# A change to a kernel

A Trainium2 kernel in raw Bass. Each change is traced through the code before it is run; then its result is given, and at the end why.

## The inputs

The reference program's inputs, by name, type and shape:

~~~text
x: float32 [64, 64, 512]
cond_2048: float32 [64, 512]
L0_cond_W_emb: float32 [512, 1024]
L0_cond_b_emb: float32 [1024]
L0_cond_g_norm: float32 [512]
L0_cond_W_qkv: float32 [512, 1536]
L0_cond_g_q: float32 [32]
L0_cond_g_k: float32 [32]
L0_cond_W_out: float32 [512, 512]
L2_cond_W_ih: float32 [512, 1536]
L2_cond_W_hh: float32 [512, 1536]
L2_cond_b_ih: float32 [1536]
L2_cond_b_hh: float32 [1536]
L3_cond_coupling: float32 [512, 512]
L3_cond_bias: float32 [512]
~~~

## The kernel

This version passes the check below. Parts that the changes do not touch are left out, as marked.

~~~python
from contextlib import ExitStack
import concourse.bass as bass
from concourse import mybir
ALU = mybir.AluOpType
ACT = mybir.ActivationFunctionType
AX = mybir.AxisListType
F32 = mybir.dt.float32
F16 = mybir.dt.float16
I32 = mybir.dt.int32
WS = 64.0
PART = 128
EPS = 1e-6
HEADS = 16
DT, EPSILON, ALPHA, BETA, CLAMP = 0.01, 0.08, 0.7, 0.8, 20.0
HALF = DT / 2
BH, BF = BETA * HALF * EPSILON, BETA * DT * EPSILON
HHE = DT * DT * EPSILON / 6
E2_W = -HALF * HALF * EPSILON
E3_Q = -0.5 * (1 - DT * HALF * EPSILON)
E3_W = -0.5 * DT * HALF * EPSILON * (1 - BH)
E3_Q2 = -0.5 * DT * HALF * EPSILON
S_Q = -2 / 3 + HHE * (1 - BH)
S_W = -HHE * (1 - BH * (1 - BH))
S_Q2, S_Q3 = 1 / 3 + HHE * BH, 2 / 3 - HHE
P_ALL = DT * EPSILON / 6
P_W = P_ALL * (1 + 2 * (1 - BH) + 2 * (1 - BH * (1 - BH)) + 1 - BF * (1 - BH * (1 - BH)))
P_KEEP, P_SHIFT = 1 - BETA * P_W, ALPHA * P_W
P_Q = P_W + P_ALL * (-2 - 2 * (1 - BH) - 1 + BF * (1 - BH))
P_Q2, P_Q3, P_Q4 = P_ALL * (2 - 2 * BH + BF * BH), P_ALL * (2 - BF), P_ALL
class Pair:
    def __init__(self, n, half, u):
        self.n, self.half, self.u = n, half, u
        self.before = half - 1 if u == 0 else half
    def later(self, d, count):
        n = self.n + d
        return None if isinstance(n, int) and n >= count else n
def need(eng, sem, value):
    if isinstance(value, int) and value <= 0:
        return
    eng.wait_ge(sem, value)
def program(nc, x, cond, W_emb, b_emb, g_norm, W_qkv, g_q, g_k, W_out, W_ih, W_hh, b_ih, b_hh,
            coupling, bias, out, rows_dram):
    B, T, D = x.shape
    KC = D // PART
    G3 = W_ih.shape[1]
    DH = D // HEADS
    NPAIR = B // 2
    TOK = 2 * T
    assert TOK == PART and KC == 4 and B == 64 and T == 64
    with ExitStack() as ctx:
        def sb(name, shape, dt=F32, stack=ctx):
            return stack.enter_context(nc.sbuf_tensor(name, shape, dt))
        def sem(name, stack=ctx):
            return stack.enter_context(nc.semaphore(name))
        XR = sb("XR", [PART, T, KC, B])
        condT = sb("condT", [PART, KC, B])
        ident = sb("ident", [PART, PART])
        Wx = sb("Wx", [PART, 2, KC, G3], F16)
        later = dict(
            Wih=Wx, Whh=sb("Whh", [PART, 2, KC, G3], F16), Cp=sb("Cp", [PART, 2, KC, D], F16),
            seedRZ=sb("seedRZ", [PART, 2, KC, B]), seedN=sb("seedN", [PART, 2, KC, B]),
            biasT=sb("biasT", [PART, KC]), biasF=sb("biasF", [PART, KC, B]), alphas=sb("alphas", [PART, 1]), pshift=sb("pshift", [PART, 1]))
        with ExitStack() as attn:
            keep = dict(
                front=sb("front", [PART, 9, D], F32, attn), x_in=[sem(f"x_in{u}", attn) for u in range(2)],
                Wqkv=Wx, Wo=sb("Wo", [PART, 2, KC, D], F16, attn),
                modA=sb("modA", [PART, KC, B], F32, attn), modB=sb("modB", [PART, KC, B], F32, attn),
                WT=sb("WT", [PART, 2, KC, B], F32, attn), lidx=sb("lidx", [PART, 2, KC], F32, attn),
                gqk=sb("gqk", [PART, 1], F32, attn),
                Vbd=[sb(f"Vbd{u}", [PART, 2, 2, HEADS // 2, 64], F16, attn) for u in range(2)])
            with ExitStack() as s:
                setup(nc, s, XR, condT, ident, keep, later, cond, W_emb, b_emb, g_norm, W_qkv, g_q, g_k, b_ih, b_hh, bias, x, rows_dram)
            with ExitStack() as s:
                attention_and_sampling(nc, s, XR, ident, keep, later, x, rows_dram, W_out, coupling, W_hh, W_ih)
        with ExitStack() as s:
            recurrences(nc, s, XR, condT, later, out)
def setup(nc, ctx, XR, condT, ident, keep, later, cond, W_emb, b_emb, g_norm, W_qkv, g_q, g_k, b_ih, b_hh, bias, x, rows_dram):
    B, D = cond.shape
    KC = D // PART
    G3 = W_qkv.shape[1]
    DH = g_q.shape[0]
    Wqkv, modA, modB = keep["Wqkv"], keep["modA"], keep["modB"]
    WT, lidx, gqk, Vbd = keep["WT"], keep["lidx"], keep["gqk"], keep["Vbd"]
    seedRZ, seedN, biasT, alphas, pshift = (later[n] for n in ("seedRZ", "seedN", "biasT", "alphas", "pshift"))
    def sb(name, shape, dt=F32):
        return ctx.enter_context(nc.sbuf_tensor(name, shape, dt))
    def sem(name):
        return ctx.enter_context(nc.semaphore(name))
    room = XR[:, :, :, :].rearrange("p t c b -> p (t c b)")
    wq32 = room[:, 0:KC * G3].rearrange("p (c n) -> p c n", c=KC)
    we32 = room[:, KC * G3:KC * (G3 + 2 * D)].rearrange("p (c n) -> p c n", c=KC)
    bihT = sb("bihT", [PART, 3 * KC])
    bhhT = sb("bhhT", [PART, 3 * KC])
    brz = sb("brz", [PART, 2 * KC])
    condtok = sb("condtok", [B, D])
# ... lines 96 to 102 left out
    i0 = sb("i0", [B, D])
    i0h = sb("i0h", [B, D], F16)
    w1 = sb("w1", [B, D])
    psC = ctx.enter_context(nc.psum_tensor("psC", [PART, KC, B], F32))
    psW = ctx.enter_context(nc.psum_tensor("psW", [PART, KC, B], F32))
    psE = ctx.enter_context(nc.psum_tensor("psE", [PART, 2 * KC, B], F32))
# ... lines 109 to 111 left out
    rows_out = sem("rows_out")
    consts = sem("consts")
    grid_step = sem("grid_step")
    rows_ready, w1_ready = sem("rows_ready"), sem("w1_ready")
# ... lines 116 to 119 left out
    def _(sp):
        sp.dma_start(condtok[:, :], cond).then_inc(cond_in, 16)
        sp.dma_start(we32, W_emb.rearrange("(c p) n -> p c n", p=PART)).then_inc(wemb_in, 16)
        for c in range(KC):
            sp.dma_start(wq32[:, c, :], W_qkv[c * PART:(c + 1) * PART, :]).then_inc(wqkv_in[c], 16)
        for u in range(2):
            sp.dma_start(keep["front"][:, u, :], x[2 * u:2 * u + 2, :, :].rearrange("b t d -> (b t) d")).then_inc(keep["x_in"][u], 16)
        sp.wait_ge(rows_ready, 1)
        sp.dma_start(rows_dram, i0h[:, :]).then_inc(rows_out, 16)
        sp.wait_ge(rows_out, 16)
    @block.gpsimd
    def _(pool):
        nc.gpsimd.memset(ident[:, :], 0.0).then_inc(consts, 1)
        pool.wait_ge(consts, 1)
        nc.gpsimd.affine_select(out=ident[:, :], in_=ident[:, :], compare_op=ALU.not_equal, fill=1.0, base=0,
                                pattern=[[-1, PART]], channel_multiplier=1).then_inc(consts, 1)
        nc.gpsimd.iota(lidx[:, :, :], pattern=[[-1, 2], [PART, KC]], base=0, channel_multiplier=1,
                       allow_small_or_imprecise_dtypes=True).then_inc(consts, 1)
        for v in Vbd:
            nc.gpsimd.memset(v[:, :, :, :, :], 0.0).then_inc(consts, 1)
        nc.gpsimd.memset(alphas[:, :], ALPHA)
        nc.gpsimd.memset(pshift[:, :], P_SHIFT)
        with nc.allow_non_contiguous_dma("small vectors, laid along the partitions"):
            pool.dma_start(bemb[:, :], b_emb.rearrange("(c p) -> p c", p=PART)).then_inc(small_in, 16)
            pool.dma_start(gnorm[:, :], g_norm.rearrange("(c p) -> p c", p=PART)).then_inc(small_in, 16)
            for n, g in enumerate((g_q, g_k)):
                for q in range(PART // DH):
                    pool.dma_start(gq[q * DH:(q + 1) * DH, n:n + 1], g.rearrange("(p a) -> p a", a=1)).then_inc(small_in, 16)
            pool.dma_start(bihT[:, :], b_ih.rearrange("(c p) -> p c", p=PART)).then_inc(small_in, 16)
            pool.dma_start(bhhT[:, :], b_hh.rearrange("(c p) -> p c", p=PART)).then_inc(small_in, 16)
            pool.dma_start(biasT[:, :], bias.rearrange("(c p) -> p c", p=PART)).then_inc(small_in, 16)
    @block.scalar
    def _(act):
        act.wait_ge(cond_T, 1)
        nc.scalar.activation(condT[:, :, :], psC[:, :, :], ACT.Copy).then_inc(cond_kept, 1)
        for c in range(KC):
            act.wait_ge(wqkv_in[c], 16)
            nc.scalar.activation(Wqkv[:, 0, c, :], wq32[:, c, :], ACT.Copy, scale=WS).then_inc(hi_done, 1)
    @block.vector
    def _(dve):
# ... lines 160 to 172 left out
        dve.wait_ge(grid_step, 6)
        v.tensor_tensor(i0[:, :], ir[:, :], igt[:, :], ALU.subtract).then_inc(grid_step, 1)
        dve.wait_ge(grid_step, 7)
        v.tensor_copy(i0h[:, :], i0[:, :]).then_inc(rows_ready, 1)
        v.tensor_tensor(w1[:, :], ix[:, :], i0[:, :], ALU.subtract).then_inc(w1_ready, 1)
        dve.wait_ge(w1_T, 1)
        v.tensor_copy(WT[:, 1, :, :], psW[:, :, :])
        v.tensor_scalar(WT[:, 0, :, :], psW[:, :, :], -1.0, 1.0, ALU.mult, ALU.add)
        for c in range(KC):
            dve.wait_ge(hi_done, c + 1)
            v.scalar_tensor_tensor(out=Wqkv[:, 1, c, :], in0=wq32[:, c, :], scalar=WS, in1=Wqkv[:, 0, c, :],
                                   op0=ALU.mult, op1=ALU.subtract)
        dve.wait_ge(small_in, 16 * (5 + 2 * (PART // DH)))
        v.tensor_tensor(brz[:, :], bihT[:, 0:2 * KC], bhhT[:, 0:2 * KC], ALU.add).then_inc(brz_done, 1)
        v.tensor_scalar(seedN[:, 0, :, :], bhhT[:, 2 * KC:3 * KC].unsqueeze(2).broadcast_to([PART, KC, B]), WS, None, ALU.mult)
# ... lines 188 to 201 left out
    def _(pe):
        pe.wait_ge(consts, 2)
        pe.wait_ge(cond_in, 16)
        for c in range(KC):
# ... lines 206 to 214 left out
            for c in range(KC):
                last = nc.tensor.matmul(psE[:, m, :], we32[:, c, m * PART:(m + 1) * PART], condT[:, c, :],
                                        start=(c == 0), stop=(c == KC - 1))
        last.then_inc(emb_done, 1)
def attention_and_sampling(nc, ctx, XR, ident, keep, later, x, rows_dram, W_out, coupling, W_hh, W_ih):
    B, T, D = x.shape
    KC = D // PART
    G3 = W_ih.shape[1]
    DH = D // HEADS
    NP = B // 2
    Whh, Cp, Wih = later["Whh"], later["Cp"], later["Wih"]
    Wqkv, Wo, modA, modB = keep["Wqkv"], keep["Wo"], keep["modA"], keep["modB"]
    WT, lidx, gqk, Vbd = keep["WT"], keep["lidx"], keep["gqk"], keep["Vbd"]
    def sb(name, shape, dt=F32):
        return ctx.enter_context(nc.sbuf_tensor(name, shape, dt))
    def sem(name):
        return ctx.enter_context(nc.semaphore(name))
    front = keep["front"]
    xtok = [front[:, u, :] for u in range(2)]
    yt = [front[:, 2 + u, :] for u in range(2)]
    xa = front[:, 4, :].rearrange("p (c b t) -> p c b t", c=KC, b=2)
    sq = front[:, 5:7, :]
    xn = [front[:, 7 + u, :].bitcast(F16).rearrange("p (i c n) -> p i c n", i=2, c=KC) for u in range(2)]
    wih32 = [front[:, 3 * j:3 * j + 3, :].rearrange("p a n -> p (a n)") for j in range(3)]
    QK, X = slice(0, 2 * HEADS), slice(2 * HEADS, 2 * HEADS + 1)
    ss, ms, rs, rt = (sb(n, [PART, 2 * HEADS + 1]) for n in ("ss", "ms", "rs", "rt"))
    qn = sb("qn", [PART, 2, D])
    qkT = sb("qkT", [PART, 2, 2, KC, PART], F16)
    S = sb("S", [PART, HEADS, T])
    mx = sb("mx", [PART, 4, 4])
    den = sb("den", [PART, HEADS])
    rden = sb("rden", [PART, HEADS])
    PT = sb("PT", [PART, 2, HEADS // 2, PART], F16)
    oT = sb("oT", [PART, 2, KC, PART], F16)
    x1 = sb("x1", [PART, 2, KC, 2, T], F16)
    rows = [sb(f"rows{u}", [PART, D], F16) for u in range(2)]
    E = [sb(f"E{u}", [PART, 2, KC, D], F16) for u in range(2)]
    um = [sb(f"um{u}", [PART, 2, KC, T]) for u in range(2)]
    room = [E[u][:, :, :, :].rearrange("p t c n -> p (t c n)").bitcast(F32) for u in range(2)]
    wo32, cp32 = (r.rearrange("p (c n) -> p c n", c=KC) for r in room)
    def ps(name, shape):
        return ctx.enter_context(nc.psum_tensor(name, shape, F32))
    psQ = ps("psQ", [PART, 3, D])
    psS = ps("psS", [PART, 4, D])
    psO = ps("psO", [PART, KC, PART])
    psL = [psQ[:, b, :].rearrange("p (v c t) -> p v c t", v=2, c=KC) for b in range(2)]
    psP = psQ[:, 2, :].rearrange("p (c b t) -> p c b t", c=KC, b=2)
    def turned(j):
        return psS[:, j, :].rearrange("p (c n) -> p c n", c=KC)
    x_in = keep["x_in"]
    rows_in = [sem(f"rows_in{u}") for u in range(2)]
    ssx_done, ms_done, rs_step, y_done = sem("ssx_done"), sem("ms_done"), sem("rs_step"), sem("y_done")
    xy_T, xT_kept, xa_done, xb_done = sem("xy_T"), sem("xT_kept"), sem("xa_done"), sem("xb_done")
    xn_hi, xn_ready = sem("xn_hi"), sem("xn_ready")
    qkv_done, sq_done, ssq_done, qn_done = sem("qkv_done"), sem("sq_done"), sem("ssq_done"), sem("qn_done")
    v_hi, v_ready = sem("v_hi"), sem("v_ready")
    qk_T, qk_hi, qk_ready = sem("qk_T"), sem("qk_hi"), sem("qk_ready")
    sc_done, mx_done, sub_done, exp_done = sem("sc_done"), sem("mx_done"), sem("sub_done"), sem("exp_done")
    den_done, rden_done, p_done = sem("den_done"), sem("rden_done"), sem("p_done")
    p_T, pt_hi, pt_ready = sem("p_T"), sem("pt_hi"), sem("pt_ready")
    mix_done, o_hi, o_ready = sem("mix_done"), sem("o_hi"), sem("o_ready")
    proj_done, x1_done, x1_hi, x1_ready = sem("proj_done"), sem("x1_done"), sem("x1_hi"), sem("x1_ready")
    e_built, samp_done, um_done, us_done, x2_done = (sem(n) for n in ("e_built", "samp_done", "um_done", "us_done", "x2_done"))
    passed = sem("passed")
    room_in = [sem(f"room_in{u}") for u in range(2)]
    wo_plus, wo_hi, wo_lo, cT_done, cp_hi, cp_lo, whh_hi, whh_lo, wih_hi, wih_lo = (
        sem(n) for n in ("wo_plus", "wo_hi", "wo_lo", "cT_done", "cp_hi", "cp_lo", "whh_hi", "whh_lo", "wih_hi", "wih_lo"))
    scaled = sem("scaled")
    wih_in = [sem(f"wih_in{j}") for j in range(3)]
    block = ctx.enter_context(nc.Block())
    def turned_coupling(c):
        return (psS[:, 0, :], psS[:, 1, :], psO[:, :, :].rearrange("p c n -> p (c n)"), psQ[:, 2, :])[c]
    LOAD_WHH = {0: (0,), 1: (1, 2), 2: (3,)}
    FIRST, LAST = -2, NP + 3
    def run(eng, slot):
        def at(i):
            def pair(d):
                n = i + d
                return Pair(n, n // 2, n % 2) if 0 <= n < NP else None
            return pair
        for i in range(FIRST, LAST):
            slot(at(i), i)
    @block.sync
    def _(sp):
        def load_x(p):
            if isinstance(p.n, int) and p.n < 2:
                return
            need(sp, xy_T, p.n - 1)
            sp.dma_start(xtok[p.u][:, :], x_rows(p)).then_inc(x_in[p.u], 16)
        def x_rows(p):
            return x[bass.ds(p.n * 2, 2), :, :].rearrange("b t d -> (b t) d")
        def load_rows(p):
            for b in range(2):
                need(sp, e_built, p.n * 2 + b - 1)
                sp.dma_start(rows[b][:, :], rows_dram[bass.ds(p.n * 2 + b, 1), :].rearrange("a n -> (a n)")
                             .partition_broadcast(PART)).then_inc(rows_in[b], 16)
        def load_whh(c):
            if c == 0:
                sp.wait_ge(cT_done, KC)
            elif c == 1:
                sp.wait_ge(wo_lo, 1)
            else:
                sp.wait_ge(whh_lo, c - 1)
            sp.dma_start(room[1 - c % 2][:, 0:G3], W_hh[c * PART:(c + 1) * PART, :]).then_inc(room_in[1 - c % 2], 16)
        def load_wih(c):
            if c == 0:
                sp.wait_ge(qkv_done, NP * 3)
                sp.wait_ge(ssq_done, NP * 2)
                sp.wait_ge(xy_T, NP)
                sp.wait_ge(xn_ready, NP)
            if c == 3:
                sp.wait_ge(wih_lo, 1)
            sp.dma_start(wih32[c % 3], W_ih[c * PART:(c + 1) * PART, :]).then_inc(wih_in[c % 3], 16)
# ... lines 328 to 343 left out
    def _(pool):
        def settled():
            pool.sem_inc(passed, 1)
            return nc.gpsimd
        def low_w(w, c, w32, hi, done):
            pool.wait_ge(hi, c + 1)
            settled().tensor_tensor(w[:, 1, c, :], w32, w[:, 0, c, :], ALU.subtract).then_inc(done, 1)
        def add_taps(p, b):
            pool.wait_ge(um_done, p.n * 2 + b + 1)
            us = um[b][:, 0, :, :]
            settled().tensor_tensor(us, us, um[b][:, 1, :, :], ALU.add).then_inc(us_done, 1)
            pool.wait_ge(us_done, p.n * 2 + b + 1)
            r = XR[:, :, :, bass.ds(p.n * 2 + b, 1)].rearrange("p t c a -> p c (t a)")
            settled().tensor_tensor(r, r, us, ALU.add).then_inc(x2_done, 1)
        def norm_p(p):
            pool.wait_ge(rden_done, p.n + 1)
            settled().tensor_tensor(S[:, :, :], S[:, :, :], rden[:, :].unsqueeze(2).broadcast_to([PART, HEADS, T]), ALU.mult)\
                .then_inc(p_done, 1)
        def low_x1(p):
            pool.wait_ge(x1_hi, p.n * 2 + 2)
            need(pool, samp_done, p.n * 2)
            for b in range(2):
                last = settled().tensor_tensor(x1[:, 1, :, b, :], XR[:, :, :, bass.ds(p.n * 2 + b, 1)].rearrange("p t c a -> p c (t a)"),
                                       x1[:, 0, :, b, :], ALU.subtract)
            last.then_inc(x1_ready, 1)
        def shift_x(p):
            pool.wait_ge(xa_done, p.n + 1)
            settled().tensor_tensor(xa[:, :, :, :], xa[:, :, :, :],
                            modB[:, :, bass.ds(p.n * 2, 2)].unsqueeze(3).broadcast_to([PART, KC, 2, T]), ALU.add)\
                .then_inc(xb_done, 1)
        def low_x(p):
            pool.wait_ge(xn_hi, p.n + 1)
            settled().tensor_tensor(xn[p.u][:, 1, :, :], xa[:, :, :, :].rearrange("p c b t -> p c (b t)"), xn[p.u][:, 0, :, :],
                            ALU.subtract).then_inc(xn_ready, 1)
        def slot(pair, i):
            if p := pair(1):
# ... lines 380 to 394 left out
            if i == 0:
                pool.wait_ge(wo_hi, 1)
                settled().tensor_tensor(Wo[:, 1, :, :], wo32, Wo[:, 0, :, :], ALU.subtract).then_inc(wo_lo, 1)
                low_w(Whh, 0, room[1][:, 0:G3], whh_hi, whh_lo)
        run(pool, slot)
    @block.scalar
    def _(act):
        def a(out, in_, f=ACT.Copy, **k):
            return nc.scalar.activation(out, in_, f, **k)
        def squares_x(p):
            act.wait_ge(x_in[p.u], p.half * 16 + 16)
            need(act, ms_done, p.n)
            need(act, xy_T, p.n - 1)
            a(yt[p.u][:, :], xtok[p.u][:, :], ACT.Square, accum_out=ss[:, X]).then_inc(ssx_done, 1)
        def high_qk(p):
            act.wait_ge(qk_T, p.n + 1)
            need(act, sc_done, p.n)
            a(qkT[:, 0, 0, :, :], turned(0), scale=gqk[:, 0:1]).then_inc(qk_hi, 1)
            a(qkT[:, 0, 1, :, :], turned(1)).then_inc(qk_hi, 1)
        def high_whh(c):
            act.wait_ge(room_in[1 - c % 2], 32 if c < 2 else 48)
            w = room[1 - c % 2][:, 0:G3]
            a(w, w, scale=WS).then_inc(scaled, 1)
            act.wait_ge(scaled, c + 2)
            a(Whh[:, 0, c, :], w).then_inc(whh_hi, 1)
        def high_wih(c):
            act.wait_ge(wih_in[c % 3], 16 if c < 3 else 32)
            a(wih32[c % 3], wih32[c % 3], scale=WS).then_inc(scaled, 1)
            act.wait_ge(scaled, KC + c + 2)
            a(Wih[:, 0, c, :], wih32[c % 3]).then_inc(wih_hi, 1)
        def squares_qk(p, n):
            act.wait_ge(qkv_done, p.n * 3 + n + 1)
            need(act, ssq_done, p.n * 2 + n - 1)
            a(sq[:, n, :], psQ[:, n, :], ACT.Square).then_inc(sq_done, 1)
        def high_v(p):
            act.wait_ge(qkv_done, p.n * 3 + 3)
            need(act, mix_done, p.n - 1)
            for b in range(2):
                for r in range(2):
                    src = psQ[b * T:(b + 1) * T, 2, :].rearrange("p (j r d) -> p j r d", r=2, d=DH)[:, :, r, :]
                    a(Vbd[p.u][r * T:(r + 1) * T, b, 0, :, r * DH:(r + 1) * DH], src).then_inc(v_hi, 1)
        def high_p(p):
            act.wait_ge(p_T, p.n + 1)
            need(act, mix_done, p.n)
            for h in range(2):
                a(PT[:, 0, 4 * h:4 * h + 4, :].rearrange("p (r j) n -> p r (j n)", r=2), psS[:, 2 * h:2 * h + 2, 256:512])\
                    .then_inc(pt_hi, 1)
        def exps(p):
            act.wait_ge(sub_done, p.n + 1)
            a(S[:, :, :], S[:, :, :], ACT.Exp).then_inc(exp_done, 1)
        def high_o(p):
            act.wait_ge(mix_done, p.n + 1)
            need(act, proj_done, p.n)
            a(oT[:, 0, :, :], psO[:, :, :]).then_inc(o_hi, 1)
        def high_x1(p):
            act.wait_ge(x1_done, p.n * 2 + 2)
            need(act, samp_done, p.n * 2)
            for b in range(2):
                a(x1[:, 0, :, b, :], XR[:, :, :, bass.ds(p.n * 2 + b, 1)].rearrange("p t c a -> p c (t a)")).then_inc(x1_hi, 1)
        def keep_xT(p):
            act.wait_ge(xy_T, p.n + 1)
            for b in range(2):
                last = a(XR[:, :, :, bass.ds(p.n * 2 + b, 1)].rearrange("p t c a -> p c (t a)"),
                         psS[:, 2, :].rearrange("p (c b t) -> p c b t", c=KC, b=2)[:, :, b, :])
            last.then_inc(xT_kept, 1)
        def high_x(p):
            act.wait_ge(xb_done, p.n + 1)
            need(act, qkv_done, (p.n - 1) * 3)
            a(xn[p.u][:, 0, :, :], xa[:, :, :, :].rearrange("p c b t -> p c (b t)")).then_inc(xn_hi, 1)
# ... lines 464 to 509 left out
    def _(dve):
        v = nc.vector
        STEPS = 11
        LOWS = (4, 6)
        EARLY = 4
        def low_qk(p, n):
            dve.wait_ge(qk_hi, p.n * 2 + n + 1)
            need(dve, sc_done, p.n)
            if n == 0:
                v.scalar_tensor_tensor(out=qkT[:, 1, 0, :, :], in0=turned(0), scalar=gqk[:, 0:1],
                                       in1=qkT[:, 0, 0, :, :], op0=ALU.mult, op1=ALU.subtract)
            else:
                v.tensor_tensor(qkT[:, 1, 1, :, :], turned(1), qkT[:, 0, 1, :, :], ALU.subtract).then_inc(qk_ready, 1)
        def scale_x(p):
            dve.wait_ge(rs_step, p.n * STEPS + STEPS)
            dve.wait_ge(x_in[p.u], p.half * 16 + 16)
            need(dve, xy_T, p.n - 1)
            v.tensor_scalar(yt[p.u][:, :], xtok[p.u][:, :], rs[:, X], None, ALU.mult).then_inc(y_done, 1)
        def build_tap(p, b, k):
            if k == 0:
                dve.wait_ge(rows_in[b], p.n * 16 + 16)
                need(dve, samp_done, p.n * 2 + b - 1)
                if isinstance(p.n, int) and p.n == 0:
                    dve.wait_ge(whh_lo, KC)
            t, c = k // KC, k % KC
            e = v.tensor_scalar(E[b][:, t, c, :], rows[b][:, :], lidx[:, t, c:c + 1], None, ALU.is_equal)
            if k == 2 * KC - 1:
                e.then_inc(e_built, 1)
        def means(n, qk, x):
            if x:
                dve.wait_ge(ssx_done, x.n + 1)
                last = v.tensor_scalar(ms[:, X], ss[:, X], 1.0 / D, EPS, ALU.mult, ALU.add)
            if qk:
                dve.wait_ge(ssq_done, qk.n * 2 + 2)
                last = v.tensor_scalar(ms[:, QK], ss[:, QK], 1.0 / DH, EPS * WS * WS, ALU.mult, ALU.add)
            last.then_inc(ms_done, 1)
        def rsqrt_step(n, cols, k):
            m, r, t = ms[:, cols], rs[:, cols], rt[:, cols]
            if k == 0:
                dve.wait_ge(ms_done, n + 1)
                o = v.tensor_scalar(t.bitcast(I32), m.bitcast(I32), 1, None, ALU.logical_shift_right)
            else:
                dve.wait_ge(rs_step, n * STEPS + k)
                if k == 1:
# ... lines 554 to 556 left out
                elif k % 3 == 0:
                    o = v.scalar_tensor_tensor(out=t, in0=t, scalar=-0.5, in1=m, op0=ALU.mult, op1=ALU.mult)
                else:
                    o = v.scalar_tensor_tensor(out=r, in0=t, scalar=1.5, in1=r, op0=ALU.add, op1=ALU.mult)
            o.then_inc(rs_step, 1)
        def sums_qk(p, n):
            dve.wait_ge(sq_done, p.n * 2 + n + 1)
            v.tensor_reduce(ss[:, n * HEADS:(n + 1) * HEADS], sq[:, n, :].rearrange("p (h d) -> p h d", d=DH), AX.X, ALU.add)\
                .then_inc(ssq_done, 1)
        def scale_qk(p):
            dve.wait_ge(rs_step, p.n * STEPS + 3 * STEPS)
            need(dve, qk_T, p.n)
            for n in range(2):
                v.tensor_tensor(qn[:, n, :].rearrange("p (h d) -> p h d", d=DH), psQ[:, n, :].rearrange("p (h d) -> p h d", d=DH),
                                rs[:, n * HEADS:(n + 1) * HEADS].unsqueeze(2).broadcast_to([PART, HEADS, DH]), ALU.mult)\
                    .then_inc(qn_done, 1)
        def low_v(p):
            for b in range(2):
                for r in range(2):
                    dve.wait_ge(v_hi, p.n * 4 + 2 * b + 2)
                    src = psQ[b * T:(b + 1) * T, 2, :].rearrange("p (j r d) -> p j r d", r=2, d=DH)[:, :, r, :]
                    dst = Vbd[p.u][r * T:(r + 1) * T, b, :, :, r * DH:(r + 1) * DH]
                    last = v.tensor_tensor(dst[:, 1, :, :], src, dst[:, 0, :, :], ALU.subtract)
            last.then_inc(v_ready, 1)
        def low_p(p):
            for h in range(2):
                dve.wait_ge(pt_hi, p.n * 2 + h + 1)
                hi, lo = (PT[:, i, 4 * h:4 * h + 4, :].rearrange("p (r j) n -> p r (j n)", r=2) for i in range(2))
                last = v.tensor_tensor(lo, psS[:, 2 * h:2 * h + 2, 256:512], hi, ALU.subtract)
            last.then_inc(pt_ready, 1)
        def subtract_max(p):
            sc = psS[:, :, 0:256].rearrange("p r (c k) -> p r c k", c=4)
            dve.wait_ge(sc_done, p.n + 1)
            v.tensor_reduce(mx[:, :, :], sc, AX.X, ALU.max).then_inc(mx_done, 1)
            dve.wait_ge(mx_done, p.n + 1)
            need(dve, p_T, p.n)
            v.tensor_tensor(S[:, :, :].rearrange("p (c r) k -> p r c k", r=4), sc,
                            mx[:, :, :].unsqueeze(3).broadcast_to([PART, 4, 4, T]), ALU.subtract).then_inc(sub_done, 1)
        def weigh_taps(p, b):
            dve.wait_ge(samp_done, p.n * 2 + b + 1)
            need(dve, x2_done, p.n * 2 + b - 1)
            v.tensor_tensor(um[b][:, :, :, :].rearrange("p v c t -> p (v c) t"),
                            psL[b].rearrange("p v c t -> p (v c) t"),
                            WT[:, :, :, bass.ds(p.n * 2 + b, 1)].rearrange("p v c a -> p (v c) a").broadcast_to([PART, 2 * KC, T]),
                            ALU.mult).then_inc(um_done, 1)
        def sum_p(p):
            dve.wait_ge(exp_done, p.n + 1)
            v.tensor_reduce(den[:, :], S[:, :, :], AX.X, ALU.add).then_inc(den_done, 1)
            dve.wait_ge(den_done, p.n + 1)
            need(dve, p_done, p.n)
            v.reciprocal(rden[:, :], den[:, :]).then_inc(rden_done, 1)
        def low_o(p):
            dve.wait_ge(o_hi, p.n + 1)
            v.tensor_tensor(oT[:, 1, :, :], psO[:, :, :], oT[:, 0, :, :], ALU.subtract).then_inc(o_ready, 1)
        def residual(p):
            dve.wait_ge(proj_done, p.n + 1)
            dve.wait_ge(xT_kept, p.n + 1)
            for b in range(2):
                r = XR[:, :, :, bass.ds(p.n * 2 + b, 1)].rearrange("p t c a -> p c (t a)")
                v.scalar_tensor_tensor(out=r, in0=psP[:, :, b, :], scalar=1.0 / (WS * WS), in1=r,
                                       op0=ALU.mult, op1=ALU.add).then_inc(x1_done, 1)
        def modulate(p):
            dve.wait_ge(xy_T, p.n + 1)
            need(dve, xn_ready, p.n)
            v.tensor_tensor(xa[:, :, :, :], psS[:, 3, :].rearrange("p (c b t) -> p c b t", c=KC, b=2),
                            modA[:, :, bass.ds(p.n * 2, 2)].unsqueeze(3).broadcast_to([PART, KC, 2, T]), ALU.mult)\
                .then_inc(xa_done, 1)
        def slot(pair, i):
# ... lines 625 to 668 left out
            if i == -1:
                for c in range(KC):
                    dve.wait_ge(cp_hi, c + 1)
                    v.scalar_tensor_tensor(out=Cp[:, 1, c, :], in0=turned_coupling(c), scalar=WS, in1=Cp[:, 0, c, :],
                                           op0=ALU.mult, op1=ALU.subtract).then_inc(cp_lo, 1)
                dve.wait_ge(room_in[0], 16)
                for c in range(KC):
# ... lines 676 to 680 left out
    def _(pe):
        mm = nc.tensor.matmul
        TERMS = ((0, 0), (0, 1), (1, 0))
        def turn_qk(p):
            pe.wait_ge(qn_done, p.n * 2 + 2)
            need(pe, sub_done, p.n)
            need(pe, pt_ready, p.n)
            need(pe, qk_ready, p.n)
            for n in range(2):
                for c in range(KC):
                    last = nc.tensor.transpose(turned(n)[:, c, :], qn[:, n, c * PART:(c + 1) * PART], ident[:, :])
            last.then_inc(qk_T, 1)
# ... lines 693 to 711 left out
        def turn_p(p):
            pe.wait_ge(p_done, p.n + 1)
            need(pe, pt_ready, p.n)
            late = p.later(3, NP)
            if late is not None:
                need(pe, xT_kept, late + 1)
                need(pe, xa_done, late + 1)
            for j in range(HEADS // 2):
                o = psS[:, j // 2, 256 + (j % 2) * PART:256 + (j % 2 + 1) * PART]
                last = nc.tensor.transpose(o, S[:, 2 * j:2 * j + 2, :].rearrange("p h k -> p (h k)"), ident[:, :])
            last.then_inc(p_T, 1)
        def scores(p):
            pe.wait_ge(qk_ready, p.n + 1)
            late = p.later(2, NP)
            if late is not None:
                need(pe, xT_kept, late + 1)
                need(pe, xa_done, late + 1)
            need(pe, sub_done, p.n)
            need(pe, pt_ready, p.n)
            for c in range(4):
                for b in range(2):
                    for t, (i, j) in enumerate(TERMS):
                        for r in range(4):
                            rows_ = slice(r * DH, (r + 1) * DH)
                            last = mm(psS[b * T:(b + 1) * T, r, c * T:(c + 1) * T],
                                      qkT[rows_, i, 0, c, b * T:(b + 1) * T], qkT[rows_, j, 1, c, b * T:(b + 1) * T],
                                      start=(t == 0), stop=(t == 2))
            last.then_inc(sc_done, 1)
        def sample(p, b):
            pe.wait_ge(e_built, p.n * 2 + b + 1)
            pe.wait_ge(x1_ready, p.n + 1)
            late = p.later(3, NP)
            need(pe, qn_done, NP * 2 if late is None else late * 2 + b + 1)
            need(pe, um_done, p.n * 2 + b - 1)
            o = psL[b]
            for t in range(2):
                for m in range(KC):
                    for c in range(KC):
                        for i in range(2):
                            last = mm(o[:, t, m, :], E[b][:, t, c, m * PART:(m + 1) * PART], x1[:, i, c, b, :],
                                      start=(c == 0 and i == 0), stop=(c == KC - 1 and i == 1))
            last.then_inc(samp_done, 1)
        def mix(p):
            pe.wait_ge(pt_ready, p.n + 1)
            pe.wait_ge(v_ready, p.n + 1)
            need(pe, o_ready, p.n)
            for j in range(HEADS // 2):
                for b in range(2):
                    for t, (i, k) in enumerate(TERMS):
                        last = mm(psO[(j % 2) * 64:(j % 2 + 1) * 64, j // 2, b * T:(b + 1) * T],
                                  Vbd[p.u][:, b, i, j, :], PT[:, k, j, b * T:(b + 1) * T], start=(t == 0), stop=(t == 2))
            last.then_inc(mix_done, 1)
        def proj(p):
            pe.wait_ge(o_ready, p.n + 1)
            late = p.later(2, NP)
            if late is not None:
                need(pe, v_ready, late + 1)
            need(pe, x1_done, p.n * 2)
            for m in range(KC):
                for c in range(KC):
                    for t, (i, j) in enumerate(TERMS):
                        last = mm(psP[:, m, :, :].rearrange("p b t -> p (b t)"), Wo[:, i, c, m * PART:(m + 1) * PART], oT[:, j, c, :],
                                  start=(c == 0 and t == 0), stop=(c == KC - 1 and t == 2))
            last.then_inc(proj_done, 1)
        def turn_x(p):
            pe.wait_ge(y_done, p.n + 1)
            pe.wait_ge(x_in[p.u], p.half * 16 + 16)
            need(pe, sub_done, p.n - 2)
            need(pe, pt_ready, p.n - 3)
            need(pe, xT_kept, p.n)
            need(pe, xa_done, p.n)
            for n, src in ((2, xtok[p.u]), (3, yt[p.u])):
                for c in range(KC):
                    last = nc.tensor.transpose(turned(n)[:, c, :], src[:, c * PART:(c + 1) * PART], ident[:, :])
            last.then_inc(xy_T, 1)
        def slot(pair, i):
# ... lines 788 to 819 left out
def recurrences(nc, ctx, XR, condT, later, out):
    B, T, D = out.shape
    KC = D // PART
    G3 = 3 * D
    GC = G3 // PART
    def sb(name, shape, dt=F32):
        return ctx.enter_context(nc.sbuf_tensor(name, shape, dt))
    def sem(name):
        return ctx.enter_context(nc.semaphore(name))
# ... lines 829 to 831 left out
    def two(name, shape, dt=F32):
        return [sb(f"{name}{u}", shape, dt) for u in range(2)]
    F = [PART, KC, B]
# ... lines 835 to 845 left out
    def bank(name):
        return ctx.enter_context(nc.psum_tensor(name.replace("ps", "ps_"), [PART, 2, KC, B], F32))
    psRZ, psN, psF, psT, psQ, psH, psE, psS = (bank(n) for n in ("psRZ", "psN", "psF", "psT", "psQ", "psH", "psE", "psS"))
# ... lines 849 to 851 left out
    SQ, SP = psS[:, 0, :, :], psS[:, 1, :, :]
# ... lines 853 to 855 left out
    S = {n: sem("s_" + n) for n in names.split()}
    out_sent = [sem(f"out_sent{u}") for u in range(2)]
    block = ctx.enter_context(nc.Block())
    def run(eng, first, step):
        first()
        for t in range(T):
            step(Pair(t, t // 2, t % 2))
    def has(t, d):
        return t.n + d < T
    def xr(n):
        return XR[:, bass.ds(n, 1), :, :].rearrange("p a c b -> p (a c b)")
    def flat(ap):
        return ap.rearrange("p c b -> p (c b)")
    def both(ap):
        return ap.rearrange("p v c b -> p (v c b)")
    @block.tensor
    def _(pe):
        mm = nc.tensor.matmul
        TERMS = ((0, 0), (0, 1), (1, 0))
        def gate_products(W_, src, part, gates):
            for g in gates:
                o = psRZ[:, g // KC, g % KC, :] if g < 2 * KC else psN[:, part, g - 2 * KC, :]
                for c in range(KC):
                    for i, j in TERMS:
                        last = mm(o, W_[:, i, c, g * PART:(g + 1) * PART], src[:, j, c, :], start=False, stop=False, skip_group_check=True)
            return last
        def gi_front(n):
            pe.wait_ge(S["xs_ready"], n + 1)
            pe.wait_ge(S["seeded_rz"], n + 1)
            gate_products(Wih, xs, 1, range(0, GC // 2))
        def gi_back(n):
            gate_products(Wih, xs, 1, range(GC // 2, 2 * KC))
            pe.wait_ge(S["seeded_n"], n + 1)
            gate_products(Wih, xs, 1, range(2 * KC, GC)).then_inc(S["gi_done"], 1)
        def gh_front(n):
            pe.wait_ge(S["hs_ready"], n + 1)
            gate_products(Whh, hs, 0, range(0, GC // 2))
        def gh_back(n):
            gate_products(Whh, hs, 0, range(GC // 2, 2 * KC)).then_inc(S["rz_done"], 1)
            gate_products(Whh, hs, 0, range(2 * KC, GC)).then_inc(S["gn_done"], 1)
# ... lines 896 to 908 left out
        def first():
            for ps in (psRZ, psN):
                mm(both(ps), Cp[:, 0, 0, 0:PART], Cp[:, 0, 0, :], start=True, stop=True).then_inc(S["marked"], 1)
            for n in range(2):
                gi_front(n)
                gi_back(n)
                gh_front(n)
                gh_back(n)
# ... lines 917 to 932 left out
        def a(out, in_, f=ACT.Copy, **k):
            return nc.scalar.activation(out, in_, f, **k)
        def high_xs(n):
            need(act, S["gi_done"], n)
            act.sem_inc(S["act_passed"], 1)
            a(xs[:, 0, :, :].rearrange("p c b -> p (c b)"), xr(n)).then_inc(S["xs_hi"], 1)
        def seed_rz(n):
            need(act, S["sig_done"], n)
            a(both(psRZ), both(seedRZ)).then_inc(S["seeded_rz"], 1)
        def seed_n(n):
            need(act, S["bn_done"], n)
            a(both(psN), both(seedN)).then_inc(S["seeded_n"], 1)
        def sigmoids(n):
            act.wait_ge(S["rz_done"], n + 1)
            need(act, S["an_done"], n)
            need(act, S["zd_done"], n)
            a(both(rz), both(psRZ), ACT.Sigmoid, scale=1.0 / WS).then_inc(S["sig_done"], 1)
        def tanh_n(n):
            act.wait_ge(S["bn_done"], n + 1)
            need(act, S["h_done"], n)
            a(nn, bn[:, :, :], ACT.Tanh, scale=1.0 / WS).then_inc(S["nn_done"], 1)
        def high_h(n):
            act.wait_ge(S["h_done"], n + 1)
            need(act, S["gn_done"], n + 1)
            a(hs[:, 0, :, :], Hf[:, :, :]).then_inc(S["hs_hi"], 1)
        def of_p(n):
            act.wait_ge(S["P_done"], n + 1)
            need(act, S["W_done"], n)
            a(Zp[:, :, :], P[:, :, :], ACT.Identity, scale=-BETA, bias=alphas[:, 0:1]).then_inc(S["Z_done"], 1)
            a(PA, P[:, :, :], ACT.Identity, scale=P_KEEP, bias=pshift[:, 0:1]).then_inc(S["PA_done"], 1)
        def state(t, s):
            if s:
                act.wait_ge(S["q_done"], t.n * 3 + s)
            else:
                act.wait_ge(S["Q_done"], t.n + 1)
            return (qs[s - 1] if s else Qs[t.u]), (2.0 if s == 3 else 1.0)
        def tanhs(t, s):
            q, k = state(t, s)
            a(ts_[:, 0, :, :], q[:, :, :], ACT.Tanh, scale=k).then_inc(S["ts_hi"], 1)
            need(act, S["ts_ready"], t.n * 4 + s)
            a(th, q[:, :, :], ACT.Tanh, scale=k).then_inc(S["th_done"], 1)
        def square(t, s):
            q, k = state(t, s)
            need(act, S["w_done"], t.n * 4 + s)
            a(sq, q[:, :, :], ACT.Square, scale=k).then_inc(S["sq_done"], 1)
# ... lines 978 to 1018 left out
    def _(dve):
        v = nc.vector
        def stt(out, in0, scalar, in1, op1=ALU.add):
            return v.scalar_tensor_tensor(out=flat(out), in0=flat(in0), scalar=scalar, in1=flat(in1), op0=ALU.mult, op1=op1)
        def gate_a(n):
            dve.wait_ge(S["sig_done"], n + 1)
            dve.wait_ge(S["gn_done"], n + 1)
            v.tensor_tensor(an[:, :, :], psN[:, 0, :, :], rz[:, 0, :, :], ALU.mult).then_inc(S["an_done"], 1)
        def gate_b(n):
            dve.wait_ge(S["an_done"], n + 1)
            need(dve, S["nn_done"], n)
            v.tensor_tensor(bn[:, :, :], psN[:, 1, :, :], an[:, :, :], ALU.add).then_inc(S["bn_done"], 1)
        def apart(n, old):
            dve.wait_ge(S["nn_done"], n + 1)
            need(dve, S["zd_done"], n)
            v.tensor_tensor(dn[:, :, :], old[:, :, :], nn, ALU.subtract).then_inc(S["d_done"], 1)
        def new_h(n):
            dve.wait_ge(S["zd_done"], n + 1)
            need(dve, S["X3_done"], n)
            need(dve, S["hs_ready"], n + 1)
            v.tensor_tensor(Hf[:, :, :], nn, en[:, :, :], ALU.add).then_inc(S["h_done"], 1)
        def low_t(t, s):
            dve.wait_ge(S["th_done"], t.n * 4 + s + 1)
            v.tensor_tensor(ts_[:, 1, :, :], th, ts_[:, 0, :, :], ALU.subtract).then_inc(S["ts_ready"], 1)
        def cubic(t, s, q):
            dve.wait_ge(S["sq_done"], t.n * 4 + s + 1)
            v.scalar_tensor_tensor(out=flat(ws[:, :, :]), in0=flat(sq), scalar=-3.0 - (6 / DT if s == 3 else 0.0), in1=flat(q[:, :, :]),
                                   op0=ALU.add, op1=ALU.mult).then_inc(S["w_done"], 1)
        def rest(t, s, base, k=-HALF / 3):
            dve.wait_ge(S["w_done"], t.n * 4 + s + 1)
            stt(rs, ws, k, base).then_inc(S["r_done"], 1)
        def add_f(t, s, q, k=HALF / WS):
            dve.wait_ge(S["r_done"], t.n * 4 + s + 1)
            dve.wait_ge(S["f_done"], t.n * 4 + s + 1)
            return stt(q, psF[:, s % 2, :, :], k, rs)
        def turn_out(n, u, half):
            dve.wait_ge(S["ob_done"], n + 1)
            need(dve, out_sent[u], half * (8 * 16))
            v.transpose(flat(ot[u]), flat(ob[u])).then_inc(S["ot_done"], 1)
        def first():
            gate_a(0)
            gate_b(0)
            apart(0, condT)
            new_h(0)
# ... lines 1063 to 1135 left out
    def _(pool):
        def settled():
            pool.sem_inc(S["passed"], 1)
            return nc.gpsimd
        def tt(out, in0, in1, op=ALU.add):
            return settled().tensor_tensor(flat(out), flat(in0), flat(in1), op)
        def low_xs(n):
            pool.wait_ge(S["xs_hi"], n + 1)
            settled().tensor_tensor(xs[:, 1, :, :].rearrange("p c b -> p (c b)"), xr(n), xs[:, 0, :, :].rearrange("p c b -> p (c b)"),
                            ALU.subtract).then_inc(S["xs_ready"], 1)
        def low_h(n, src):
            pool.wait_ge(S["hs_hi"], n + 1)
            tt(hs[:, 1, :, :], src, hs[:, 0, :, :], ALU.subtract).then_inc(S["hs_ready"], 1)
        def stream(n, u):
            pool.wait_ge(S["h_done"], n + 1)
            need(pool, S["ob_done"], n - 1)
            need(pool, S["X3b_done"], n - 1)
            settled().tensor_tensor(flat(X3[u]), xr(n), flat(Hf), ALU.add).then_inc(S["X3_done"], 1)
        def with_bias(n, u):
            pool.wait_ge(S["X3_done"], n + 1)
            need(pool, S["V_done"], n)
            tt(X3b, X3[u], biasF).then_inc(S["X3b_done"], 1)
        def part_z(n):
            pool.wait_ge(S["sig_done"], n + 1)
            pool.wait_ge(S["d_done"], n + 1)
            need(pool, S["h_done"], n)
            tt(en, rz[:, 1, :, :], dn, ALU.mult).then_inc(S["zd_done"], 1)
        def less_p(n):
            pool.wait_ge(S["P_done"], n + 1)
            pool.wait_ge(S["X3b_done"], n + 1)
            need(pool, S["E1_done"], n)
            tt(V, X3b, P, ALU.subtract).then_inc(S["V_done"], 1)
        def drift(n, u):
            pool.wait_ge(S["Q_done"], n + 1)
            pool.wait_ge(S["Z_done"], n + 1)
            tt(W, Qs[u], Zp).then_inc(S["W_done"], 1)
        def add_q(n, u):
            pool.wait_ge(S["Q_done"], n + 2)
            need(pool, S["ot_done"], n - 1)
            tt(ob[u], X3[u], Qs[1 - u]).then_inc(S["ob_done"], 1)
        def first():
            settled().tensor_copy(flat(P), flat(condT)).then_inc(S["P_done"], 1)
            low_xs(0)
            low_h(0, condT)
            low_xs(1)
            part_z(0)
            stream(0, 0)
            low_h(1, Hf)
            with_bias(0, 0)
            less_p(0)
            low_xs(2)
# ... lines 1187 to 1205 left out
    def _(sp):
        def step(t):
            sp.wait_ge(S["ot_done"], t.n + 1)
            for q in range(4):
                for h in range(2):
                    dst = out[h * 32:(h + 1) * 32, bass.ds(t.n, 1), :].rearrange("b a (c q f) -> b (a c) q f", q=4, f=32)[:, :, q, :]
                    src = ot[t.u][q * 32:(q + 1) * 32, :, :].rearrange("p c (h f) -> p c h f", h=2)[:, :, h, :]
                    sp.dma_start(dst, src).then_inc(out_sent[t.u], 16)
        run(sp, lambda: None, step)
        for s in out_sent:
            sp.wait_ge(s, (T // 2) * 8 * 16)
_INS = ["x", "cond_2048", "L0_cond_W_emb", "L0_cond_b_emb", "L0_cond_g_norm", "L0_cond_W_qkv", "L0_cond_g_q", "L0_cond_g_k",
        "L0_cond_W_out", "L2_cond_W_ih", "L2_cond_W_hh", "L2_cond_b_ih", "L2_cond_b_hh", "L3_cond_coupling", "L3_cond_bias"]
def kernel(**inputs):
# ... lines 1220 to 1224 left out
    for name in _INS:
        a = np.ascontiguousarray(inputs[name])
        arrays[f"in_{name}"] = a
        args.append(nc.dram_tensor(f"in_{name}", a.shape, mybir.dt.from_np(a.dtype), kind="ExternalInput").ap())
    shape = inputs["x"].shape
    out = nc.dram_tensor("out", shape, F32, kind="ExternalOutput").ap()
    rows = nc.dram_tensor("rows_dram", (shape[0], shape[2]), F16, kind="Internal").ap()
# ... lines 1232 to 1235 left out
~~~

## The check

Each version is built for the chip and then run in the instruction-level simulator with its race detector on. The run must end, and the outputs must be finite and agree with the reference within bounds. A version can fail by a data race, a semaphore race, a deadlock, NaN or inf, wrong values, a read of memory that it has not written, or a refusal by the build. The simulator fills memory that was never written with NaN and refuses most reads of bytes that still belong to an earlier tile.

## Change 1, to the kernel above

~~~diff
--- before.py
+++ after.py
@@ -67,7 +67,7 @@
                 modA=sb("modA", [PART, KC, B], F32, attn), modB=sb("modB", [PART, KC, B], F32, attn),
                 WT=sb("WT", [PART, 2, KC, B], F32, attn), lidx=sb("lidx", [PART, 2, KC], F32, attn),
                 gqk=sb("gqk", [PART, 1], F32, attn),
-                Vbd=[sb(f"Vbd{u}", [PART, 2, 2, HEADS // 2, 64], F16, attn) for u in range(2)])
+                Vt=[sb(f"Vt{u}", [PART, 2, D], F16, attn) for u in range(2)])
             with ExitStack() as s:
                 setup(nc, s, XR, condT, ident, keep, later, cond, W_emb, b_emb, g_norm, W_qkv, g_q, g_k, b_ih, b_hh, bias, x, rows_dram)
             with ExitStack() as s:
@@ -80,7 +80,7 @@
     G3 = W_qkv.shape[1]
     DH = g_q.shape[0]
     Wqkv, modA, modB = keep["Wqkv"], keep["modA"], keep["modB"]
-    WT, lidx, gqk, Vbd = keep["WT"], keep["lidx"], keep["gqk"], keep["Vbd"]
+    WT, lidx, gqk, Vt = keep["WT"], keep["lidx"], keep["gqk"], keep["Vt"]
     seedRZ, seedN, biasT, alphas, pshift = (later[n] for n in ("seedRZ", "seedN", "biasT", "alphas", "pshift"))
     def sb(name, shape, dt=F32):
         return ctx.enter_context(nc.sbuf_tensor(name, shape, dt))
@@ -135,8 +135,6 @@
                                 pattern=[[-1, PART]], channel_multiplier=1).then_inc(consts, 1)
         nc.gpsimd.iota(lidx[:, :, :], pattern=[[-1, 2], [PART, KC]], base=0, channel_multiplier=1,
                        allow_small_or_imprecise_dtypes=True).then_inc(consts, 1)
-        for v in Vbd:
-            nc.gpsimd.memset(v[:, :, :, :, :], 0.0).then_inc(consts, 1)
         nc.gpsimd.memset(alphas[:, :], ALPHA)
         nc.gpsimd.memset(pshift[:, :], P_SHIFT)
         with nc.allow_non_contiguous_dma("small vectors, laid along the partitions"):
@@ -224,7 +222,7 @@
     NP = B // 2
     Whh, Cp, Wih = later["Whh"], later["Cp"], later["Wih"]
     Wqkv, Wo, modA, modB = keep["Wqkv"], keep["Wo"], keep["modA"], keep["modB"]
-    WT, lidx, gqk, Vbd = keep["WT"], keep["lidx"], keep["gqk"], keep["Vbd"]
+    WT, lidx, gqk, Vt = keep["WT"], keep["lidx"], keep["gqk"], keep["Vt"]
     def sb(name, shape, dt=F32):
         return ctx.enter_context(nc.sbuf_tensor(name, shape, dt))
     def sem(name):
@@ -272,7 +270,7 @@
     sc_done, mx_done, sub_done, exp_done = sem("sc_done"), sem("mx_done"), sem("sub_done"), sem("exp_done")
     den_done, rden_done, p_done = sem("den_done"), sem("rden_done"), sem("p_done")
     p_T, pt_hi, pt_ready = sem("p_T"), sem("pt_hi"), sem("pt_ready")
-    mix_done, o_hi, o_ready = sem("mix_done"), sem("o_hi"), sem("o_ready")
+    mix0_done, mix_done, o_hi, o_ready = sem("mix0_done"), sem("mix_done"), sem("o_hi"), sem("o_ready")
     proj_done, x1_done, x1_hi, x1_ready = sem("proj_done"), sem("x1_done"), sem("x1_hi"), sem("x1_ready")
     e_built, samp_done, um_done, us_done, x2_done = (sem(n) for n in ("e_built", "samp_done", "um_done", "us_done", "x2_done"))
     passed = sem("passed")
@@ -429,10 +427,7 @@
         def high_v(p):
             act.wait_ge(qkv_done, p.n * 3 + 3)
             need(act, mix_done, p.n - 1)
-            for b in range(2):
-                for r in range(2):
-                    src = psQ[b * T:(b + 1) * T, 2, :].rearrange("p (j r d) -> p j r d", r=2, d=DH)[:, :, r, :]
-                    a(Vbd[p.u][r * T:(r + 1) * T, b, 0, :, r * DH:(r + 1) * DH], src).then_inc(v_hi, 1)
+            a(Vt[p.u][:, 0, :], psQ[:, 2, :]).then_inc(v_hi, 1)
         def high_p(p):
             act.wait_ge(p_T, p.n + 1)
             need(act, mix_done, p.n)
@@ -571,13 +566,8 @@
                                 rs[:, n * HEADS:(n + 1) * HEADS].unsqueeze(2).broadcast_to([PART, HEADS, DH]), ALU.mult)\
                     .then_inc(qn_done, 1)
         def low_v(p):
-            for b in range(2):
-                for r in range(2):
-                    dve.wait_ge(v_hi, p.n * 4 + 2 * b + 2)
-                    src = psQ[b * T:(b + 1) * T, 2, :].rearrange("p (j r d) -> p j r d", r=2, d=DH)[:, :, r, :]
-                    dst = Vbd[p.u][r * T:(r + 1) * T, b, :, :, r * DH:(r + 1) * DH]
-                    last = v.tensor_tensor(dst[:, 1, :, :], src, dst[:, 0, :, :], ALU.subtract)
-            last.then_inc(v_ready, 1)
+            dve.wait_ge(v_hi, p.n + 1)
+            v.tensor_tensor(Vt[p.u][:, 1, :], psQ[:, 2, :], Vt[p.u][:, 0, :], ALU.subtract).then_inc(v_ready, 1)
         def low_p(p):
             for h in range(2):
                 dve.wait_ge(pt_hi, p.n * 2 + h + 1)
@@ -733,7 +723,7 @@
                     for t, (i, j) in enumerate(TERMS):
                         for r in range(4):
                             rows_ = slice(r * DH, (r + 1) * DH)
-                            last = mm(psS[b * T:(b + 1) * T, r, c * T:(c + 1) * T],
+                            last = mm(psS[(r % 2) * T:(r % 2 + 1) * T, r // 2 * 2 + b, c * T:(c + 1) * T],
                                       qkT[rows_, i, 0, c, b * T:(b + 1) * T], qkT[rows_, j, 1, c, b * T:(b + 1) * T],
                                       start=(t == 0), stop=(t == 2))
             last.then_inc(sc_done, 1)
@@ -755,12 +745,18 @@
             pe.wait_ge(pt_ready, p.n + 1)
             pe.wait_ge(v_ready, p.n + 1)
             need(pe, o_ready, p.n)
-            for j in range(HEADS // 2):
-                for b in range(2):
+            for b in range(2):
+                rows_ = slice(b * T, (b + 1) * T)
+                if b == 1:
+                    pe.wait_ge(mix0_done, p.n + 1)
+                for c in range(KC):
                     for t, (i, k) in enumerate(TERMS):
-                        last = mm(psO[(j % 2) * 64:(j % 2 + 1) * 64, j // 2, b * T:(b + 1) * T],
-                                  Vbd[p.u][:, b, i, j, :], PT[:, k, j, b * T:(b + 1) * T], start=(t == 0), stop=(t == 2))
-            last.then_inc(mix_done, 1)
+                        for r in range(4):
+                            h = 4 * c + r
+                            last = mm(psO[r * DH:(r + 1) * DH, c, b * T:(b + 1) * T],
+                                      Vt[p.u][rows_, i, h * DH:(h + 1) * DH],
+                                      PT[rows_, k, h // 2, (r % 2) * T:(r % 2 + 1) * T], start=(t == 0), stop=(t == 2))
+                last.then_inc(mix_done if b else mix0_done, 1)
         def proj(p):
             pe.wait_ge(o_ready, p.n + 1)
             late = p.later(2, NP)
~~~

### Trace

1. The hunks, in order.
- `keep`: `Vbd` replaced by `Vt[u]`, `[128, 2, 512]` F16, 2048 bytes per partition, the same as before (2·2·8·64·2).
- `setup`: unpacking renamed.
- `setup`: two memsets removed, with two increments of `consts`.
- `attention_and_sampling`: unpacking renamed.
- New semaphore `mix0_done`.
- `high_v`: one ACT copy `psQ[:, 2, :]` to `Vt[u][:, 0, :]`; `v_hi` rises by 1 per pair instead of 4.
- `low_v`: one DVE subtract; waits `v_hi >= p.n + 1`.
- `scores`: output moves to partitions `(r % 2) * 64`, bank `r // 2 * 2 + b` of `psS`.
- `mix`: row tile per `b`, column tile per `r`, into `psO`; PE waits on `mix0_done` between the two `b`.

2. `consts`. It now ends at 3 instead of 5. The printed waits are `consts >= 1` (pool) and `consts >= 2` (PE), both still met. Could a wait for 5 exist? Setup is partly left out and that line, if any, is not printed; no guess is made.

3. `Vt` writers and `v_hi`. `high_v` writes all of `Vt[u][:, 0, :]` and `low_v` all of `Vt[u][:, 1, :]`, so no zero fill is needed and nothing unwritten is read. Pair 0: ACT increments `v_hi` to 1, DVE waits 1. Pair 31: 32 and 32. Because DVE reads `psQ` bank 2 only after the single ACT read completes, these two reads of one pair do not meet in that bank. Reuse of `Vt[u]` from pair n−2: `need(act, mix_done, p.n - 1)`, and `mix_done` sits on the last matmul of `b = 1`, after all of `b = 0`. DVE inherits that order through `v_hi`. All partitions start at 0, one input is PSUM, F16 goes to SBUF: the operands are legal.

4. Layout of the scores. Matmul `(c, b, r)` computes head `4c + r` of batch `b`, 64 queries by 64 keys.
- (b=0, r=0): partitions 0–63, bank 0.
- (0, 1): partitions 64–127, bank 0.
- (0, 2): partitions 0–63, bank 2. (0, 3): partitions 64–127, bank 2.
- b=1: banks 1 and 3 likewise.
All four banks, all partitions, columns 0–255 are written, so `subtract_max` reads nothing stale. It writes `S` index `4c + bank`, with partition `(r % 2) * 64 + q`.

5. Does `mix` read the matching block? `turn_p` transposes `S[:, 2j:2j+2, :]`. Index `2j + h'` has `c = j // 2`, bank `2 (j % 2) + h'`, so `r // 2 = j % 2` and `b = h'`. The output has partitions `(b, k)` and columns `(r % 2, q)`, stored in bank `j // 2`, half `j % 2`. `high_p` maps `PT` index `4h + 2r' + j'` to bank `2h + r'`, half `j'`, which is index `j`. In `mix`, `h // 2 = 2c + r // 2 = j`. Example: c=1, r=3: h=7, j=3, columns 64–127 (r odd), rows of batch `b`. `Vt[rows_, i, 224:256]` is head 7's values on key tokens of `b`. Output partitions 96–127, chunk 1, feature 128+96: head 7. Last: c=3, r=3: h=15, j=7, features 480–511. The arithmetic of the layout agrees.

6. Accumulation bits in `scores`. For fixed `(c, b)`, `t = 0` issues four `start=True` matmuls. Banks and quadrants: r=0 bank b quadrants 0–1, r=1 bank b quadrants 2–3, r=2 and r=3 the same in bank 2+b. The Trainium skill, "PSUM — Partial Sum Buffer", states that a first matmul clears bits over the bank only on the quadrants it writes, so the four groups do not clear one another. The next `(c, b)` starts after `t = 2` closes these groups, and it clears bits, not data. Sums are right if the writes do not collide.

7. Accumulation bits in `mix`. `psO` is 512 fp32, one bank. For fixed `(b, c)` the four `r` take four different quadrants, three terms each, and finish before the next `c`. Operands `Vt` and `PT` both start at partition `b * 64`, K=64, M=32, output start 0/32/64/96, so each tile position matches its operands. Within one `b` all matmuls share a row tile and differ only by column tile.

8. Row tiles in `mix`. b=0 (rows 0–63) and b=1 (rows 64–127) write the same bank on the same quadrants, columns 0–63 and 64–127 of each chunk. Is that ordered? `last.then_inc(mix0_done)` is on the last b=0 matmul, and `pe.wait_ge(mix0_done, p.n + 1)` precedes b=1: pair 0 waits 1, pair 31 waits 32. One incrementer, one value per pair, so no semaphore race and no cycle. The next pair's b=0 waits `o_ready >= p.n`, which follows `mix_done`. This hazard is closed by an explicit wait.

9. Row tiles in `scores`. The operands are `qkT[rows_, ...]` with `rows_ = r * 32 .. r * 32 + 32`, so each `r` is a different row tile. Before the change the bank was `r`: each row tile owned a bank, and the two `b` in a bank were column tiles of one row tile. After it, r=0 (rows 0–31) and r=1 (rows 32–63) are consecutive instructions into bank `b`, and r=2, r=3 into bank `2 + b`. No wait or increment lies between them; the only increment is `sc_done` at the end. The Trainium skill, "TensorE: Matmul & The Clock Gate", states that matmuls in distinct row groups start a few nanoseconds apart and run concurrently, so program order does not separate them. The PSUM page quotes the vendor's guide: different column tiles may share a bank, different row tiles may not access one bank at the same time, and software must synchronise them.

10. Does the quadrant split close step 9? r=0 always writes partitions 0–63 and r=1 always 64–127, so in every bank each quadrant is written by one row tile only. The measured collision between row tiles concerns one bank and one quadrant, and different quadrants were clean for pairs of different engines. For two TensorE row tiles in different quadrants of one bank there is only the vendor's rule, stated per bank with no exception for partitions. The suspicion therefore stays open: the first such pair is c=0, b=0, t=0, r=0 and r=1 of pair 0, on every schedule.

11. Remaining waits. `scores` keeps its waits on `qk_ready`, `xT_kept`, `xa_done`, `sub_done`, `pt_ready` and touches the same bank and column range as before. `high_o` waits `mix_done`, which covers both `b`. The `slot` bodies are partly left out; the extra PE wait depends only on PE's own earlier matmul.

12. Weighing. Layout, counts and accumulation bits hold, and the row-tile hazard in `mix` is closed by `mix0_done`. The one open fault is the unsynchronised pair of row tiles in one `psS` bank in `scores`, met in the first pair before any `mix`. It escapes only if conflicts are tracked per quadrant. The forecast is a PSUM bank conflict reported as a race, with a pass as the alternative.

Verdict before the run: it fails with a data race (chance of passing: 38 in 100).

### Result

The version passed the check. It also gave the right result on a Trainium2 chip.

## Why change 1 passed

A near version failed with a data race:

~~~text
PsumBankConflict: PSUM bank conflict (core 0): PE WRITE(psO) and the earlier PE WRITE(psO) both use PSUM bank 7, partitions 0-31, and nothing orders them: the earlier instruction is PE instruction #313 and engine PE is only synchronized with PE instructions through #284. PSUM collision: two Tensor Engine matmuls from different row tiles (stationary operands at SBUF partitions 0 and 64, tiling mode 64x32) write the same PSUM bank quadrant (partitions 0-31 and 0-31) without ordering. The PE array runs different row tiles of one tiling mode concurrently; on trn2 this is NRT error 1004 (PSUM_COLLISION) at 4 or more fp32 columns per matmul and silently wrong sums at 1-2 columns.
[cut]
~~~

From that version to this one:

~~~diff
--- before.py
+++ after.py
@@ -271,5 +271,5 @@
     den_done, rden_done, p_done = sem("den_done"), sem("rden_done"), sem("p_done")
     p_T, pt_hi, pt_ready = sem("p_T"), sem("pt_hi"), sem("pt_ready")
-    mix_done, o_hi, o_ready = sem("mix_done"), sem("o_hi"), sem("o_ready")
+    mix0_done, mix_done, o_hi, o_ready = sem("mix0_done"), sem("mix_done"), sem("o_hi"), sem("o_ready")
     proj_done, x1_done, x1_hi, x1_ready = sem("proj_done"), sem("x1_done"), sem("x1_hi"), sem("x1_ready")
     e_built, samp_done, um_done, us_done, x2_done = (sem(n) for n in ("e_built", "samp_done", "um_done", "us_done", "x2_done"))
@@ -746,7 +746,9 @@
             pe.wait_ge(v_ready, p.n + 1)
             need(pe, o_ready, p.n)
-            for c in range(KC):
-                for b in range(2):
-                    rows_ = slice(b * T, (b + 1) * T)
+            for b in range(2):
+                rows_ = slice(b * T, (b + 1) * T)
+                if b == 1:
+                    pe.wait_ge(mix0_done, p.n + 1)
+                for c in range(KC):
                     for t, (i, k) in enumerate(TERMS):
                         for r in range(4):
@@ -755,5 +757,5 @@
                                       Vt[p.u][rows_, i, h * DH:(h + 1) * DH],
                                       PT[rows_, k, h // 2, (r % 2) * T:(r % 2 + 1) * T], start=(t == 0), stop=(t == 2))
-            last.then_inc(mix_done, 1)
+                last.then_inc(mix_done if b else mix0_done, 1)
         def proj(p):
             pe.wait_ge(o_ready, p.n + 1)
~~~

The weakest place is `mix`. `psO` is one bank, and the two values of `b` take operands at `rows_ = slice(b * T, (b + 1) * T)`, partitions 0 and 64, so two row tiles write the same quadrants `psO[r * DH:(r + 1) * DH, ...]`.

Two lines order them: `last.then_inc(mix_done if b else mix0_done, 1)` on the last b=0 matmul, and `pe.wait_ge(mix0_done, p.n + 1)` before b=1. The near version alternates `b` inside `for c` with no wait. Its message names `psO`, bank 7, partitions 0-31 and stationary operands at partitions 0 and 64, which are the `r = 0` matmuls of b=0 and b=1, since only `r = 0` writes partitions 0-31.

The deciding rule comes from the message: two row tiles of one tiling mode must not write the same bank quadrant unordered. The Trainium skill, "PSUM — Partial Sum Buffer", reports that collision as measured per bank and quadrant, while the vendor sentence it quotes forbids sharing a whole bank, which is wider than the message.

`scores` meets the narrower rule: in each bank, even `r` writes partitions 0–63 and odd `r` writes 64–127, so every quadrant has one row tile. The chip run gave the right result with that layout; no chip run of the near version is shown.

The trace in hindsight. Steps 10 and 12 went wrong. Step 10 found that "in every bank each quadrant is written by one row tile only" and that the measured collision concerns one bank and one quadrant, then kept the suspicion open on the vendor's per-bank sentence. Step 12 called that pair "the one open fault" and rested its forecast on per-bank tracking, unchecked, although it named the condition that held: "It escapes only if conflicts are tracked per quadrant."

The printed index `psS[(r % 2) * T:(r % 2 + 1) * T, r // 2 * 2 + b, ...]` shows disjoint quadrants, and the PSUM page states its guarding rule by bank and quadrant. The passing version contains this unordered pair, and neither run failed on it. Step 8 had already closed the real hazard.

Step 1 miscounts: `Vbd` took 2·2·8·64·2 = 4096 bytes per partition, `Vt` takes 2·512·2 = 2048, half as much and not "the same as before". The layout and semaphore counts of steps 2 to 8 hold.

To carry over. When a change moves matmul outputs between PSUM banks or partitions, list for each bank and 32-partition quadrant which row tiles write it. A quadrant with two row tiles of one tiling mode needs a wait on the earlier matmul's completion or an explicit drain; row tiles on disjoint quadrants of one bank passed here without one.
